# A change to a kernel

A Trainium2 kernel in raw Bass. Each change is traced through the code before it is run; then its result is given, and at the end why.

## The inputs

From the reference program:

~~~python
kernel_name = 'mk_flamingo_gated_d2_seqx_r4_d0dbe0'
~~~

The reference program's inputs, by name, type and shape:

~~~text
x: float32 [4, 512, 512]
ctx_512: float32 [4, 512, 128]
g_xattn: float32 [2]
g_ffn: float32 [2]
L0_ffn_w_gate: float32 [512, 8]
L0_ffn_w_gate_up: float32 [8, 512, 512]
L0_ffn_w_down: float32 [8, 256, 512]
L0_ffn_w_sh_gate_up: float32 [512, 2048]
L0_ffn_w_sh_down: float32 [1024, 512]
L1_ffn_gate_w: float32 [512, 32]
L1_ffn_wg: float32 [32, 512, 192]
L1_ffn_wu: float32 [32, 512, 192]
L1_ffn_wd: float32 [32, 192, 512]
L1_ffn_sg: float32 [512, 384]
L1_ffn_su: float32 [512, 384]
L1_ffn_sd: float32 [384, 512]
~~~

## The kernel

This version passes the check below. Parts that the changes do not touch are left out, as marked.

~~~python
from contextlib import ExitStack
import concourse.bass as bass
from concourse import mybir
ALU = mybir.AluOpType
ACT = mybir.ActivationFunctionType
AX = mybir.AxisListType
F32 = mybir.dt.float32
F32R = mybir.dt.float32r
I32 = mybir.dt.int32
P = 128
B, S, H = 4, 512, 512
TOK = B * S
TT = TOK // P
TPB = S // P
QH, KVH = 32, 8
D = H // QH
# ... lines 17 to 21 left out
LAG_MAX, LAG_NEG, LAG_EXP, LAG_OUT = 1, 2, 3, 4
TURN_NEG_AT, TURN_OUT_AT, TURN_AT, PV_AT = 1, 3, (6, 7, 10, 12), 2
COPY_OUT_AT, COPY_NEG_AT, COPY_TURN_AT, SCALE_AT = 1, 2, (4, 5, 6, 7), 4
def make_attention(nc, layer, t):
    x = t["x"]
    with ExitStack() as ctx:
        def sb(name, shape, dt=F32):
            return ctx.enter_context(nc.sbuf_tensor(f"{name}_{layer}", shape, dt))
        def sem(name):
            return t["sem"]("attn_" + name)
# ... lines 32 to 53 left out
        ctx_loaded, gate_loaded = sem("ctx_loaded"), sem("gate_loaded")
        x_loaded = [sem(f"x_loaded_{b}") for b in range(B)]
        ln_stats, ln_var, ln_rstd, ln_done = sem("ln_stats"), sem("ln_var"), sem("ln_rstd"), sem("ln_done")
        gate_ready, ctx_sorted, pool_set, filled = sem("gate_ready"), sem("ctx_sorted"), sem("pool_set"), sem("filled")
        q_hi, k_hi, stacked = sem("q_hi"), sem("k_hi"), sem("stacked")
        turned, turn_copied = sem("turned"), sem("turn_copied")
        max_scored, max_taken = sem("max_scored"), sem("max_taken")
        neg_hi, neg_split, neg_turned, neg_copied = sem("neg_hi"), sem("neg_split"), sem("neg_turned"), sem("neg_copied")
        neg_placed = [sem("neg_placed_even"), sem("neg_placed_odd")]
        scored, exped, v_ready, pv_done = sem("scored"), sem("exped"), sem("v_ready"), sem("pv_done")
        out_copied, out_turned = sem("out_copied"), sem("out_turned")
        recip_raw, recip_ready, out_read, x_added = sem("recip_raw"), sem("recip_ready"), sem("out_read"), sem("x_added")
# ... lines 66 to 79 left out
        def _(sp):
# ... lines 81 to 90 left out
            def step(it, k):
                u = stage(it, k, LAG_NEG)
                if u is None:
                    return
                par, slot = (k - LAG_NEG) % 2, (k - LAG_NEG) % RING
                sp.wait_ge(neg_copied, u + 1)
                for part in range(2):
                    dst = 48 + part
                    sp.dma_start(q_turned[dst:P:64, slot, :, :].bitcast(F32),
                                 neg_rows[part * G:(part + 1) * G, par, :].bitcast(F32)).then_inc(neg_placed[par], 16)
            steps(sp, step)
        @block.gpsimd
        def _(pool):
# ... lines 104 to 113 left out
            def stack(it, k):
# ... lines 115 to 123 left out
                pool.tensor_copy(q[:, :, 0:3:2, :], qx[:, :, None, :].to_broadcast([P, TPB * G, 2, D])).then_inc(q_hi, 1)
                pool.tensor_copy(kk[:, :, 4:6, :], kx[:, :, None, :].to_broadcast([P, TPB, 2, D])).then_inc(k_hi, 1)
# ... lines 126 to 155 left out
            def step(it, k):
                if isinstance(it, int) and it == 0 and k < B - 1:
                    root(k + 1)
                elif isinstance(it, int) and it == 0:
                    pool.wait_ge(ln_done, TT)
                put_v(it, k)
                stack(it, k + 1)
                add_x(it, k)
                if isinstance(it, int) and it == UNITS and k >= 1:
                    root(k - 1, B)
            steps(pool, step)
        @block.tensor
        def _(pe):
# ... lines 169 to 213 left out
            def score_for_max(it, k, c, h):
# ... lines 215 to 220 left out
                first = isinstance(it, int) and it + k - LAG_MAX == 0
# ... lines 222 to 225 left out
            def score_for_exp(it, k, c, pair):
# ... lines 227 to 232 left out
                first = isinstance(it, int) and it + k - lag == 0
# ... lines 234 to 240 left out
            def probs_times_v(it, k, c):
# ... lines 242 to 244 left out
                first = isinstance(it, int) and it + k - LAG_EXP == 0
# ... lines 246 to 254 left out
            def step(it, k):
                for slot in range(TPB * G):
                    c, h = slot // G, slot % G
                    if h == PV_AT:
                        probs_times_v(it, k, c)
                    score_for_max(it, k, c, h)
                    if slot == TURN_NEG_AT:
                        turn_neg(it, k)
                    if slot == TURN_OUT_AT:
                        turn_out(it, k)
                    for n in range(4):
                        if slot == TURN_AT[n]:
                            turn_q_or_k(it, k, n)
                    if h % 2 == 0:
                        score_for_exp(it, k, c + 1, h // 2)
            steps(pe, step)
        @block.scalar
        def _(act):
# ... lines 273 to 275 left out
            for b in range(B):
                ins = act.activation(ctx_unit[:, b * KVH:(b + 1) * KVH, :, :].rearrange("p g c d -> p c g d"),
                                     ctx_tok[:, b * TPB:(b + 1) * TPB, :].rearrange("p c (g d) -> p c g d", g=KVH),
                                     ACT.Copy)
            ins.then_inc(ctx_sorted, 1)
            def copy_neg(it, k):
                if (u := stage(it, k, LAG_NEG)) is None:
                    return
                act.wait_ge(neg_turned, u + 1)
                if not isinstance(it, int) or it + k - LAG_NEG >= 2:
                    par = (k - LAG_NEG) % 2
                    act.wait_ge(neg_placed[par], 16 * u + (0 if par == 0 else -16))
                act.activation(neg_rows[:, (k - LAG_NEG) % 2, :], turn_ps[0:2 * G, :], ACT.Copy).then_inc(neg_copied, 1)
            def copy_turned(it, k, n):
                if stage(it, k, 0) is None:
                    return
                act.wait_ge(turned, 4 * it + 4 * k + n + 1)
                if n == 0 and (not isinstance(it, int) or it + k >= RING):
                    act.wait_ge(pv_done, 4 * it + 4 * (k - RING + 1))
                dst = (q_turned if n < 2 else k_turned)[:, k, n % 2, :]
                act.activation(dst, turn_ps[:], ACT.Copy).then_inc(turn_copied, 1)
            def exp(it, k, c, pair):
                if (u := stage(it, k, LAG_EXP)) is None:
                    return
                first = isinstance(it, int) and it + k - LAG_EXP == 0
                act.wait_ge(scored, 2 * TPB * u + 2 * c + pair + 1)
                if not (first and c < 2):
                    act.wait_ge(pv_done, TPB * u + (c - 1))
                act.activation(probs[:, c % 2, pair, :, :], score_ps[:, pair, :, :], ACT.Exp,
                               scale=float(D) ** -0.5).then_inc(exped, 1)
            def copy_out(it, k):
                if (u := stage(it, k, LAG_OUT)) is None:
                    return
                act.wait_ge(pv_done, TPB * u + TPB)
                if not (isinstance(it, int) and it + k - LAG_OUT == 0):
                    act.wait_ge(out_turned, u + 0)
                act.activation(out_rows[:], out_ps[:], ACT.Copy).then_inc(out_copied, 1)
            def step(it, k):
                for n in range(2 * TPB):
                    exp(it, k, n // 2, n % 2)
                    if n == COPY_OUT_AT:
                        copy_out(it, k)
                    if n == COPY_NEG_AT:
                        copy_neg(it, k)
                    for turn in range(4):
                        if n == COPY_TURN_AT[turn]:
                            copy_turned(it, k, turn)
            steps(act, step)
        @block.vector
        def _(dve):
# ... lines 326 to 331 left out
            def moments(b, n=0):
# ... lines 333 to 340 left out
                dve.tensor_scalar(var, var, EPS, None, ALU.add).then_inc(ln_var, 1)
# ... lines 342 to 352 left out
            def take_max(it, k, c, heads):
                if (u := stage(it, k, LAG_MAX)) is None:
# ... lines 355 to 361 left out
            def split_neg(it, k):
                if (u := stage(it, k, LAG_MAX)) is None:
# ... lines 364 to 366 left out
                if not isinstance(it, int) or it + k - LAG_MAX >= 2:
# ... lines 368 to 373 left out
            def scale_out(it, k):
                if (u := stage(it, k, LAG_OUT)) is None:
# ... lines 376 to 378 left out
                if not (isinstance(it, int) and it + k - LAG_OUT == 0):
# ... lines 380 to 384 left out
                if not (isinstance(it, int) and it + k - LAG_OUT == 0):
                    dve.wait_ge(x_added, u + 0)
                dve.tensor_tensor(scaled[:], turned_out[:, :, 0:D],
                                  recip[:, :, None].to_broadcast([P, TPB * G, D]), ALU.mult).then_inc(out_read, 1)
            def step(it, k):
                if isinstance(it, int) and it == 0 and k < B - 1:
                    layernorm(k + 1)
                if isinstance(it, int) and it == UNITS and k >= 1:
                    dve.wait_ge(x_added, KVH * k)
                    moments(k - 1, B)
                for n in range(TPB * G):
                    take_max(it, k, n // G, (n % G,))
                    if n == SCALE_AT:
                        scale_out(it, k)
                split_neg(it, k)
            steps(dve, step)
# ... lines 401 to 407 stand in the diff
    HC = H // P
    FC = FS // P
    FK = 2
    FW = F // FK
# ... lines 412 to 417 left out
    with ExitStack() as ctx:
        def sb(name, shape, dt=F32):
            return ctx.enter_context(nc.sbuf_tensor(f"{name}_f{layer}", shape, dt))
        def sem(name):
            return t["sem"]("ffn_" + name)
        def soft_sem(name):
            return t["soft_sems"][layer][name]
        def dram(name, shape, dt=F32):
            return nc.dram_tensor(f"{name}_f{layer}", shape, dt, kind="Internal").ap()
# ... lines 427 to 433 stand in the diff
        x_parts = sb("x_parts", [P, 2, HC, S], F32R)
        w_router = sb("w_router", [P, HC, E])
        logits_T = sb("logits_T", [E, S])
        logits = sb("logits", [P, TT, E])
# ... lines 438 to 440 left out
            tile_hot = first_use.enter_context(nc.sbuf_tensor(f"tile_hot_f{layer}", [P, HOTS, 3, P], F32R))
        w_gu = sb("w_gu", [P, 2, HC, 2 * F])
        w_dn = sb("w_dn", [FW, 2, FK, H])
        zero_tile = sb("zero_tile", [P, H])
# ... lines 445 to 451 stand in the diff
        stat1, stat2 = sb("stat1", [P, TT]), sb("stat2", [P, TT])
        expert_base = sb("expert_base", [P, E])
        token_i, tile_i, count_i = sb("token_i", [P, TT], I32), sb("tile_i", [P, 1], I32), sb("count_i", [P, P], I32)
        token_f, tile_f, spare_f, count_f = sb("token_f", [P, TT]), sb("tile_f", [P, 1]), sb("spare_f", [P, 1]), sb("count_f", [P, P])
        code_i, part_i = sb("code_i", [P, TT, K], I32), sb("part_i", [P, TT, K], I32)
        slot_of, tile_of = sb("slot_of", [P, TT, K]), sb("tile_of", [P, TT, K])
        entry = sb("entry", [P, TT, K, 3], F32R)
        entry_w = sb("entry_w", [P, TT])
        tri, ones_m = sb("tri", [P, P]), sb("ones_m", [P, P])
# ... lines 461 to 470 stand in the diff
                return first_use.enter_context(nc.sbuf_tensor(f"{name}_f{layer}", shape, F32))
            w_sh_gate, w_sh_up = sb_first("w_sh_gate", [P, HC, FS]), sb_first("w_sh_up", [P, HC, FS])
            w_sh_down = sb_first("w_sh_down", [P, FC, H])
# ... lines 474 to 480 left out
        ln_stats, ln_var, ln_rstd, ln_done = sem("ln_stats"), sem("ln_var"), sem("ln_rstd"), sem("ln_done")
        weights_in, spare_stored, const_set = (sem(n) for n in ("weights_in", "spare_stored", "const_set"))
        router_in = sem("router_in")
        xh_stored = [sem("xh_stored_even"), sem("xh_stored_odd")]
        xt_turned, xt_copied, lT_done, lT_copied, l_turned, logits_in = (sem(n) for n in
            ("xt_turned", "xt_copied", "lT_done", "lT_copied", "l_turned", "logits_in"))
        shifted, activated, chain = sem("shifted"), sem("activated"), sem("chain")
        mask_ready, ranked, ranks_read, y0_added = sem("mask_ready"), sem("ranked"), sem("ranks_read"), sem("y0_added")
        sched_ready, sched_out, sched_in = sem("sched_ready"), sem("sched_out"), sem("sched_in")
        places_ready, slot_hot_made, tile_hot_made, hot_used = (sem(n) for n in
            ("places_ready", "slot_hot_made", "tile_hot_made", "hot_used"))
        table_ready = sem("table_ready")
        gu_done, silu_done, h_done, y_done, y_read = (sem(n) for n in ("gu_done", "silu_done", "h_done", "y_done", "y_read"))
        acc_set, expert_w = sem("acc_set"), sem("expert_w")
        in_cols, gathered, xg_turned, xg_copied = sem("in_cols"), [soft_sem("gathered_a"), soft_sem("gathered_b")], sem("xg_turned"), sem("xg_copied")
        egu_done, esilu_done, eh_done, eh_turned, eh_copied, ey_done, ey_copied = (sem(n) for n in
            ("egu_done", "esilu_done", "eh_done", "eh_turned", "eh_copied", "ey_done", "ey_copied"))
        gu_hi_done, gu_split, dn_hi_done, dn_split, xg_hi, eh_hi = (sem(n) for n in
# ... lines 499 to 508 stand in the diff
            sp.dma_start(w_router[:], t["w_router"].rearrange("(c p) e -> p c e", p=P)).then_inc(router_in, 16)
            sp.wait_ge(const_set, ZEROED)
            sp.dma_start(xh_rows[TOK:ROWS, :], zero_tile[:]).then_inc(spare_stored, 16)
            sp.dma_start(acc_rows[TOK:ROWS, :], zero_tile[:]).then_inc(acc_set, 16)
# ... lines 513 to 525 left out
            sp.wait_ge(sched_ready, 1)
            sp.dma_start(sched_dram, sched_i[:]).then_inc(sched_out, 16)
            sp.wait_ge(sched_out, 16)
            sp.dma_start(sched[0:1, 0:P, :].rearrange("a i c -> a (i c)"),
                         sched_dram.rearrange("(a i) c -> a (i c)", a=1)).then_inc(sched_in, 16)
            sp.wait_ge(y0_added, TPB)
            sp.dma_start(acc_rows[0:S, :].rearrange("(n p) d -> p n d", p=P), x[:, 0:TPB, :]).then_inc(acc_set, 16)
            for b in range(1, B):
                sp.wait_ge(y_read, TPB * b + TPB)
                sp.dma_start(acc_rows[b * S:(b + 1) * S, :].rearrange("(n p) d -> p n d", p=P),
# ... lines 536 to 539 left out
            with sp.Fori(1, E // 2) as pair:
                for half in range(2):
                    e = pair * 2 + half
                    sp.wait_ge(expert_w, 48 * e)
                    sp.nop(nofuse=True)
                    sp.wait_ge(gu_split, 2 * e - 2)
                    sp.nop(nofuse=True)
                    sp.wait_ge(dn_split, e - 1)
# ... lines 548 to 554 stand in the diff
                sp.wait_ge(result_out, 16)
        @block.gpsimd
        def _(pool):
            pool.wait_ge(ln_var, 1)
            pool.tensor_tensor(out=rstd[:, TT - TPB:TT], in0=mean_var[:, TT - TPB:TT, 1], in1=minus_half[:, TT - TPB:TT],
                               op=ALU.pow).then_inc(ln_rstd, 1)
            pool.memset(zero_tile[:], 0.0).then_inc(const_set, 1)
            pool.iota(tile_i[:], pattern=[[0, 1]], base=0, channel_multiplier=1).then_inc(const_set, 1)
            pool.iota(token_i[:], pattern=[[P, TT]], base=1, channel_multiplier=1).then_inc(const_set, 1)
            pool.iota(count_i[:], pattern=[[1, P]], base=0, channel_multiplier=0).then_inc(const_set, 1)
            pool.memset(tri[:], 1.0).then_inc(const_set, 1)
            pool.memset(ones_m[:], 1.0).then_inc(const_set, 1)
            pool.memset(ones_e[:], 1.0).then_inc(const_set, 1)
            pool.memset(reset_e[:], 1.0).then_inc(const_set, 1)
            pool.memset(reset_t[:], 1.0).then_inc(const_set, 1)
# ... lines 570 to 576 stand in the diff
            pool.affine_select(out=tri[:], in_=tri[:], compare_op=ALU.is_gt, fill=0.0, base=0,
# ... lines 578 to 584 stand in the diff
            pool.wait_ge(const_set, CONSTS)
            for f in range(FC):
                pool.wait_ge(silu_done, f + 1)
                pool.tensor_tensor(out=h_T[:, f, :], in0=silu_T[:, f % NBK, :], in1=h_T[:, f, :], op=ALU.mult
# ... lines 589 to 595 left out
            def add_y0(c):
                pool.wait_ge(y_read, c + 1)
                pool.tensor_tensor(out=x[:, c, :], in0=x[:, c, :], in1=y0(c), op=ALU.add).then_inc(y0_added, 1)
# ... lines 599 to 602 left out
                add_y0(c)
            for n in range(HOTS, PAIRS):
                slot_one_hot(n)
            pool.wait_ge(table_ready, 1)
# ... lines 607 to 652 stand in the diff
            def turn_batch(b):
                for c in range(TPB):
                    pe.wait_ge(ln_done, TPB * b + c + 1)
                    if not isinstance(b, int) or TPB * b + c >= 2:
                        pe.wait_ge(xt_copied, TPB * b + (c - 1))
                    for d in range(HC):
                        mm = pe.transpose(bank[:, c % 2, d * P:(d + 1) * P],
                                          xh[:, b % 2, c, d * P:(d + 1) * P], ident[:])
                    mm.then_inc(xt_turned, 1)
            def logits_batch(b):
                pe.wait_ge(router_in, 16)
                pe.wait_ge(xt_copied, TPB * b + TPB)
                if not isinstance(b, int) or b >= 1:
                    pe.wait_ge(lT_copied, b + 0)
                for d in range(HC):
                    mm = pe.matmul(bank[0:E, 2, :], w_router[:, d, :], xT[:, d, bass.ds(b * S, S)],
                                   start=(d == 0), stop=(d == HC - 1))
                mm.then_inc(lT_done, 1)
            def turn_logits(b):
                pe.wait_ge(lT_copied, b + 1)
                if not isinstance(b, int) or b >= 1:
                    pe.wait_ge(logits_in, b + 0)
                pe.nop(nofuse=True)
                for c in range(TPB):
                    mm = pe.transpose(bank[:, 3, c * E:(c + 1) * E], logits_T[:, c * P:(c + 1) * P], ident[0:E, 0:E])
# ... lines 678 to 690 left out
            def rank():
                pe.wait_ge(mask_ready, 1)
                pe.wait_ge(const_set, CONSTS)
                for o, m in ((6, tri), (7, ones_m)):
                    mm = pe.matmul(bank[:, o, 0:TT * E], m[:], mask[:].rearrange("p t e -> p (t e)"), start=True, stop=True)
                mm.then_inc(ranked, 1)
            def table_sum(n):
                pe.wait_ge(slot_hot_made, n + 1)
                pe.wait_ge(tile_hot_made, n + 1)
                mm = pe.matmul(bank[:, TABLE_BANK, 0:3 * P], slot_hot[:, n % HOTS, :],
# ... lines 701 to 703 left out
            def shared_gu(g, f):
# ... lines 705 to 707 left out
                for w, o in ((w_sh_gate, 0), (w_sh_up, 1)):
# ... lines 709 to 711 left out
                    for d in range(HC):
                        if g == 0:
                            mm = pe.matmul(bank[:, 2 * (n % NBK) + o, :], w[:, d, f * P:(f + 1) * P],
                                           xT[:, d, 0:S], start=(d == 0), stop=(d == HC - 1))
                            continue
                        for j, (w_part, x_part) in enumerate(PRODUCTS):
                            mm = pe.matmul(bank[:, 2 * (n % NBK) + o, :], w_sh_parts[:, o, w_part, d, :],
# ... lines 719 to 723 left out
                            elif d == HC - 1 and j == 2:
# ... lines 725 to 729 left out
            def shared_group(g):
# ... lines 731 to 737 left out
                for c in range(TPB):
                    if g > 0 or c >= 2:
                        pe.wait_ge(y_read, TPB * g + (c - 1))
                    for f in range(FC):
                        mm = pe.matmul(bank[:, 6 + c % 2, :], h_T[:, f, c * P:(c + 1) * P], w_sh_down[:, f, :],
# ... lines 743 to 747 left out
            def turn_x(i, half):
                if isinstance(i, int):
                    pe.wait_ge(gathered[half], 16 * (i // 2 + 1))
                else:
                    pe.wait_ge(gathered[half], 8 * i + (16 if half == 0 else 8))
                if not isinstance(i, int) or i >= 1:
                    pe.wait_ge(xg_copied, i + 0)
                for d in range(HC):
                    mm = pe.transpose(bank[:, 6, d * P:(d + 1) * P], xg[:, half, d * P:(d + 1) * P], ident[:])
                mm.then_inc(xg_turned, 1)
            def gate_up(i, half, e):
                pe.wait_ge(gu_split, 2 * e + 2)
                pe.wait_ge(xg_copied, i + 1)
                if not isinstance(i, int) or i >= 2:
                    pe.wait_ge(eh_done, i + (-1))
                n, par = 0, pe.snap(e % 2)
                for d in range(HC):
                    for x_part, w_part in PRODUCTS:
                        mm = pe.matmul(bank[:, half, 0:2 * F], xg_T[:, half, x_part, d, :],
                                       w_gu_parts[:, bass.ds(par, 1), w_part, d, :].rearrange("p a f -> p (a f)"),
# ... lines 768 to 770 left out
            def turn_h(i, half):
                pe.wait_ge(eh_done, i + 1)
                if not isinstance(i, int) or i >= 1:
# ... lines 774 to 777 left out
            def down(i, half, e, before=None):
                pe.wait_ge(eh_copied, i + 1)
                if before is not None:
                    pe.wait_ge(ey_copied, before)
                elif not isinstance(i, int) or i >= 2:
                    pe.wait_ge(ey_copied, i + (-1))
# ... lines 784 to 796 left out
            def step(i, half):
                e_down, e_next = expert_of(i - 2), expert_of(i + 1)
                turn_h(i - 1, 1 - half)
                turn_x(i + 2, half)
                down(i - 2, half, e_down)
                gate_up(i + 1, 1 - half, e_next)
            pe.wait_ge(sched_in, 16)
            turns = pe.value_load(turns_i[0:1, 0:1], min_val=4, max_val=64)
# ... lines 805 to 812 left out
            step(2, 0)
            turn_pairs = pe.value_load(turns_i[0:1, 3:4], min_val=1, max_val=31)
            with pe.Fori(0, turn_pairs) as pair:
                for i in range(3, 7):
                    step(pair * 4 + i, i % 2)
            left_over = pe.value_load(turns_i[0:1, 4:5], min_val=0, max_val=1)
            left_from = pe.value_load(turns_i[0:1, 5:6], min_val=4, max_val=124)
            with pe.If(left_over != 0):
                step(left_from + 3, 1)
                step(left_from + 4, 0)
            turn_h(turns * 2, 0)
            down(turns * 2 - 1, 1, expert_of(turns * 2 - 1), last_tiles(2))
            down(turns * 2, 0, expert_of(turns * 2), last_tiles(1))
        @block.scalar
        def _(act):
            def copy_batch(b):
                for c in range(TPB):
                    act.wait_ge(xt_turned, TPB * b + c + 1)
                    act.activation(xT[:, :, bass.ds(b * S + c * P, P)], bank[:, c % 2, :].rearrange("p (d m) -> p d m", d=HC),
                                   ACT.Copy).then_inc(xt_copied, 1)
            def copy_logits_T(b):
# ... lines 834 to 836 left out
                act.activation(logits_T[:], bank[0:E, 2, :], ACT.Copy).then_inc(lT_copied, 1)
            def copy_logits(b):
                act.wait_ge(l_turned, b + 1)
                act.activation(logits[:, b * TPB:(b + 1) * TPB, :].rearrange("p t e -> p (t e)"),
                               bank[:, 3, 0:TPB * E], ACT.Copy).then_inc(logits_in, 1)
# ... lines 842 to 851 left out
            if layer == 0:
                act.wait_ge(shifted, 1)
                act.activation(prob[:], above[:], ACT.Exp).then_inc(activated, 1)
# ... lines 855 to 857 left out
            def shared_x_hi(g):
                act.wait_ge(gu_done, g * FC)
                act.activation(x_parts[:, 0, :, :], xT[:, :, g * S:(g + 1) * S], ACT.Copy).then_inc(sx_hi, 1)
            def shared_w_hi(n):
                f = n % FC
                for o, w in ((0, w_sh_gate), (1, w_sh_up)):
                    act.wait_ge(gate_done if o == 0 else gu_done, n)
                    act.activation(w_sh_parts[:, o, 0, :, :], w[:, :, f * P:(f + 1) * P], ACT.Copy).then_inc(sw_hi, 1)
            def shared_silu(g, f):
# ... lines 867 to 870 left out
                if g == 0:
                    act.activation(h_T[:, f, :], bank[:, 2 * (n % NBK) + 1, :], ACT.Copy)
                act.activation(silu_T[:, n % NBK, :], bank[:, 2 * (n % NBK), :], ACT.Silu).then_inc(silu_done, 1)
# ... lines 874 to 879 left out
            for c in range(TPB):
                act.wait_ge(y_done, c + 1)
                act.activation(y0(c), bank[:, 6 + c % 2, :], ACT.Copy, scale=gate[:, 0:1]).then_inc(y_read, 1)
# ... lines 883 to 890 left out
            def split_of(i):
                return act.value_load(sched[0:1, bass.ds(i, 1), 1:2].rearrange("a i c -> a (i c)"), min_val=0, max_val=E - 1)
            def gu_hi(e, piece):
                act.wait_ge(expert_w, 48 * e + 48)
                par = e % 2 if isinstance(e, int) else act.snap(e % 2)
                rows = slice(piece * HC // 2, (piece + 1) * HC // 2)
                act.activation(w_gu_parts[:, bass.ds(par, 1), 0, rows, :].rearrange("p a d f -> p (a d f)"),
                               w_gu[:, bass.ds(par, 1), rows, :].rearrange("p a d f -> p (a d f)"), ACT.Copy
                               ).then_inc(gu_hi_done, 1)
            def dn_hi(e):
                par = e % 2 if isinstance(e, int) else act.snap(e % 2)
                act.activation(w_dn_parts[:, bass.ds(par, 1), 0, :, :].rearrange("p a f h -> p (a f h)"),
                               w_dn[:, bass.ds(par, 1), :, :].rearrange("p a f h -> p (a f h)"), ACT.Copy).then_inc(dn_hi_done, 1)
            def x_hi(i, half):
                act.wait_ge(xg_turned, i + 1)
                if not isinstance(i, int) or i >= 2:
                    act.wait_ge(egu_done, i + (-1))
                act.activation(xg_T[:, half, 0, :, :].rearrange("p d m -> p (d m)"), bank[:, 6, :], ACT.Copy).then_inc(xg_hi, 1)
            def h_hi(i, half, before=None):
                act.wait_ge(eh_turned, i + 1)
                if before is not None:
                    act.wait_ge(ey_done, before)
                elif not isinstance(i, int) or i >= 2:
                    act.wait_ge(ey_done, i + (-1))
                act.activation(hg_T[:, half, 0, :, :].rearrange("p f m -> p (f m)"), bank[0:FW, 7, 0:FK * P], ACT.Copy
                               ).then_inc(eh_hi, 1)
            def silu(i, half):
                act.wait_ge(egu_done, i + 1)
                if not isinstance(i, int) or i >= 2:
                    act.wait_ge(eh_done, i + (-1))
# ... lines 921 to 933 stand in the diff
                    gu_hi(late, 1)
                silu(i, half)
                h_hi(i - 1, 1 - half)
                x_hi(i + 2, half)
                e = split_of(i)
                with act.If(e != 0):
                    gu_hi(e, 0)
                y_out(i - 2, half)
                with act.If(late != 0):
                    dn_hi(late)
# ... lines 944 to 948 left out
            turns = act.value_load(turns_i[0:1, 0:1], min_val=4, max_val=64)
# ... lines 950 to 962 left out
            step(2, 0)
            with act.Fori(1, turns) as turn:
                step(turn * 2 + 1, 1)
                step(turn * 2 + 2, 0)
# ... lines 967 to 973 stand in the diff
            for i in last:
                dve.bn_stats(stats[:, i, :], x[:, i, :]).then_inc(ln_stats, 1)
            dve.wait_ge(ln_stats, TPB)
            for i in last:
                dve.bn_aggr(mean_var[:, i, :], stats[:, i, :]).then_inc(ln_stats, 1)
            dve.wait_ge(ln_stats, 2 * TPB)
            dve.tensor_scalar(mean_var[:, TT - TPB:TT, 1], mean_var[:, TT - TPB:TT, 1], EPS, None, ALU.add).then_inc(ln_var, 1)
# ... lines 981 to 988 left out
            count = [0]
            def then(ins, signal=None, value=None):
                if signal is not None:
                    ins.then_inc(signal, 1)
                    dve.wait_ge(signal, value)
                    return
                count[0] += 1
                ins.then_inc(chain, 1)
                dve.wait_ge(chain, count[0])
            def over_e(a):
                return a[:, :, None].to_broadcast([P, TT, E])
            dve.wait_ge(const_set, CONSTS)
            if layer == 0:
                dve.wait_ge(logits_in, B)
                then(dve.tensor_reduce(stat1[:], logits[:], AX.X, ALU.max))
                dve.tensor_tensor(above[:], logits[:], over_e(stat1), ALU.subtract).then_inc(shifted, 1)
                dve.wait_ge(activated, 1)
                then(dve.tensor_reduce(stat1[:], prob[:], AX.X, ALU.add))
# ... lines 1007 to 1013 left out
            kth = top[:, :, K - 1:K].to_broadcast([P, TT, E])
            then(dve.tensor_tensor(above[:], prob[:], kth, ALU.is_gt))
            then(dve.tensor_tensor(tied[:], prob[:], kth, ALU.is_equal))
            then(dve.tensor_reduce(stat1[:], above[:], AX.X, ALU.add))
            then(dve.tensor_scalar(stat1[:], stat1[:], -1.0, float(K), ALU.mult, ALU.add))
            flat = "p t e -> p (t e)"
            then(dve.tensor_tensor_scan(tmp[:].rearrange(flat), reset_e[:].rearrange(flat), tied[:].rearrange(flat), 0.0,
                                        ALU.mult, ALU.add))
            then(dve.tensor_tensor(tmp[:], tmp[:], over_e(stat1), ALU.is_le))
            then(dve.tensor_tensor(tied[:], tied[:], tmp[:], ALU.mult))
            dve.tensor_tensor(mask[:], above[:], tied[:], ALU.add).then_inc(mask_ready, 1)
            then(dve.tensor_reduce(stat1[:], top[:, :, 0:K], AX.X, ALU.add))
            if layer == 1:
                then(dve.tensor_scalar(stat1[:], stat1[:], 1e-20, None, ALU.add))
            then(dve.reciprocal(stat2[:], stat1[:]))
            then(dve.tensor_scalar(stat2[:], stat2[:], gate[:, 0:1], None, ALU.mult))
            then(dve.tensor_tensor(weight[:], prob[:], over_e(stat2), ALU.mult))
            dve.wait_ge(ranked, 1)
            then(dve.tensor_copy(total_t[:], bank[:, 7, 0:TT * E].rearrange("p (t e) -> p e t", t=TT)), ranks_read, 1)
            flat_t = "p e t -> p (e t)"
# ... lines 1034 to 1040 stand in the diff
            then(dve.tensor_scalar(tiles_f[:], cnt_i[:], 1.0, None, ALU.max))
# ... lines 1042 to 1048 stand in the diff
            then(ins)
            then(dve.tensor_scalar(code_i[:], top_rows[:, :, 0:K], -1.0, None, ALU.add))
            then(dve.tensor_scalar(part_i[:], code_i[:], P - 1, None, ALU.bitwise_and))
            dve.tensor_copy(slot_of[:], part_i[:]).then_inc(places_ready, 1)
            then(dve.tensor_scalar(code_i[:], code_i[:], P.bit_length() - 1, None, ALU.logical_shift_right))
            then(dve.tensor_copy(tile_of[:], code_i[:]))
            then(dve.tensor_copy(entry[:, :, :, 0], token_f[:, :, None].to_broadcast([P, TT, K])))
            for k in range(K):
                then(dve.tensor_tensor(tmp[:], row1[:], top_rows[:, :, k:k + 1].to_broadcast([P, TT, E]), ALU.is_equal))
                then(dve.tensor_tensor(tmp[:], tmp[:], weight[:], ALU.mult))
                then(dve.tensor_reduce(entry_w[:], tmp[:], AX.X, ALU.add))
# ... lines 1060 to 1062 left out
            then(dve.tensor_scalar(before[:], ends_f[:], tile_f[:, 0:1], None, ALU.is_le))
            then(dve.tensor_tensor(before_n[:], before[:], tiles_f[:], ALU.mult))
            then(dve.tensor_reduce(ncol[:, 0:1], before[:], AX.X, ALU.add))
            then(dve.tensor_reduce(ncol[:, 1:2], before_n[:], AX.X, ALU.add))
            then(dve.tensor_scalar(next_e[:], ncol[:, 0:1], 1.0, None, ALU.add))
            then(dve.tensor_scalar(has_next[:], next_e[:], float(E), None, ALU.is_lt))
            then(dve.tensor_tensor(next_e[:], next_e[:], has_next[:], ALU.mult))
            then(dve.tensor_tensor(has_next[:], ncol[:, 1:2], tile_f[:], ALU.is_equal))
            then(dve.tensor_tensor(sched_f[:, 1:2], next_e[:], has_next[:], ALU.mult))
            then(dve.tensor_scalar(sched_f[:, 0:1], ncol[:, 0:1], float(E - 1), None, ALU.min))
            then(dve.tensor_scalar(turns_i[:, 0:1], ends_i[:, E - 1:E], 1, None, ALU.logical_shift_right))
            then(dve.tensor_scalar(turns_i[:, 1:2], turns_i[:, 0:1], 2.0, -1.0, ALU.mult, ALU.add))
            then(dve.tensor_scalar(turns_i[:, 2:3], turns_i[:, 0:1], 2.0, -2.0, ALU.mult, ALU.add))
            then(dve.tensor_scalar(turns_i[:, 3:4], turns_i[:, 0:1], -1.0, None, ALU.add))
# ... lines 1077 to 1083 stand in the diff
                    dve.wait_ge(hot_used, n - HOTS + 1)
                dve.scalar_tensor_tensor(tile_hot[:, n % HOTS, :, :], count_f[:, None, :].to_broadcast([P, 3, P]),
                                         tile_of[:, i, k:k + 1],
                                         entry[:, i, k, :, None].bitcast(F32).to_broadcast([P, 3, P]),
                                         ALU.is_equal, ALU.mult).then_inc(tile_hot_made, 1)
            def hots_of(n, o):
                first = ((n - FC) * 2 + o) * 3 * HC
                return range(min(PAIRS, first // EVERY), min(PAIRS, (first + 3 * HC) // EVERY))
# ... lines 1092 to 1100 left out
            def finish_table():
                dve.wait_ge(hot_used, PAIRS)
                part = tmp[:].rearrange("p t e -> p (t e)")[:, 0:P]
                then(dve.scalar_tensor_tensor(part, bank[:, TABLE_BANK, 0:P], 0.5, spare_f[:].to_broadcast([P, P]),
                                              ALU.is_lt, ALU.mult))
                then(dve.scalar_tensor_tensor(table_sb[:, 0:P, 0], bank[:, TABLE_BANK, 0:P], -1.0, part, ALU.add, ALU.add))
                then(dve.tensor_copy(table_sb[:, 0:P, 1], bank[:, TABLE_BANK, P:2 * P]))
                dve.tensor_tensor(table_sb[:, 0:P, 1], table_sb[:, 0:P, 1], bank[:, TABLE_BANK, 2 * P:3 * P], ALU.add
# ... lines 1109 to 1112 left out
            for n in range(FC, B * FC):
# ... lines 1114 to 1122 left out
                dve.tensor_tensor(h_T[:, f, :], silu_T[:, n % NBK, :], bank[:, 2 * (n % NBK) + 1, :], ALU.mult
# ... lines 1124 to 1132 left out
                for c in range(TPB):
# ... lines 1134 to 1137 left out
                    dve.scalar_tensor_tensor(xc, bank[:, 6 + c % 2, :], gate[:, 0:1], xc, ALU.mult, ALU.add).then_inc(y_read, 1)
            def split_of(i):
                return dve.value_load(sched[0:1, bass.ds(i, 1), 1:2].rearrange("a i c -> a (i c)"), min_val=0, max_val=E - 1)
            def gu_lo(e, piece):
                dve.wait_ge(gu_hi_done, 2 * e + (piece + 1))
                par = e % 2 if isinstance(e, int) else dve.snap(e % 2)
                rows = slice(piece * HC // 2, (piece + 1) * HC // 2)
                parts = w_gu_parts[:, bass.ds(par, 1), :, rows, :].rearrange("p a s d f -> p (a s) (d f)")
                dve.tensor_tensor(parts[:, 1, :], w_gu[:, bass.ds(par, 1), rows, :].rearrange("p a d f -> p (a d f)"),
                                  parts[:, 0, :].bitcast(F32), ALU.subtract).then_inc(gu_split, 1)
            def dn_lo(e):
                dve.wait_ge(dn_hi_done, e + 1)
                par = e % 2 if isinstance(e, int) else dve.snap(e % 2)
                parts = w_dn_parts[:, bass.ds(par, 1), :, :, :].rearrange("p a s f h -> p (a s) (f h)")
                dve.tensor_tensor(parts[:, 1, :], w_dn[:, bass.ds(par, 1), :, :].rearrange("p a f h -> p (a f h)"),
                                  parts[:, 0, :].bitcast(F32), ALU.subtract).then_inc(dn_split, 1)
            def x_lo(i, half):
                dve.wait_ge(xg_hi, i + 1)
                dve.tensor_tensor(xg_T[:, half, 1, :, :].rearrange("p d m -> p (d m)"), bank[:, 6, :],
                                  xg_T[:, half, 0, :, :].rearrange("p d m -> p (d m)").bitcast(F32), ALU.subtract
                                  ).then_inc(xg_copied, 1)
            def h_lo(i, half):
                dve.wait_ge(eh_hi, i + 1)
                dve.tensor_tensor(hg_T[:, half, 1, :, :].rearrange("p f m -> p (f m)"), bank[0:FW, 7, 0:FK * P],
                                  hg_T[:, half, 0, :, :].rearrange("p f m -> p (f m)").bitcast(F32), ALU.subtract
                                  ).then_inc(eh_copied, 1)
            def times_up(i, half):
                dve.wait_ge(esilu_done, i + 1)
                if not isinstance(i, int) or i >= 2:
                    dve.wait_ge(eh_turned, i + (-1))
                dve.tensor_tensor(h_tok[:, half, :], silu_g[:, half, :], bank[:, half, F:2 * F], ALU.mult).then_inc(eh_done, 1)
            def step(i, half):
                late = split_of(i - 1)
                with dve.If(late != 0):
                    gu_lo(late, 1)
                times_up(i, half)
                h_lo(i - 1, 1 - half)
                x_lo(i + 2, half)
                e = split_of(i)
                with dve.If(e != 0):
                    gu_lo(e, 0)
                with dve.If(late != 0):
                    dn_lo(late)
# ... lines 1181 to 1184 left out
            turns = dve.value_load(turns_i[0:1, 0:1], min_val=4, max_val=64)
# ... lines 1186 to 1198 left out
            step(2, 0)
            with dve.Fori(1, turns) as turn:
                step(turn * 2 + 1, 1)
                step(turn * 2 + 2, 0)
            h_lo(turns * 2, 0)
    return acc_rows
# ... lines 1205 to 1207 left out
def build_program(nc, arg, out):
    with ExitStack() as ctx:
# ... lines 1210 to 1218 left out
        soft_sems = [{name: ctx.enter_context(nc.semaphore(f"{name}_{layer}")) for name in SOFT_SEMS}
                     for layer in range(2)]
        sems = {}
        def sem(name):
            if name not in sems:
                sems[name] = ctx.enter_context(nc.semaphore(name))
            return sems[name]
# ... lines 1226 to 1236 left out
        shared = {"sem": sem, "soft_sems": soft_sems, "x": x, "ident": ident, "ident_r": ident_r, "gates": gates,
# ... lines 1238 to 1272 left out
~~~

## The check

Each version is built for the chip and then run in the instruction-level simulator with its race detector on. The run must end, and the outputs must be finite and agree with the reference within bounds. A version can fail by a data race, a semaphore race, a deadlock, NaN or inf, wrong values, a read of memory that it has not written, or a refusal by the build. The simulator fills memory that was never written with NaN and refuses most reads of bytes that still belong to an earlier tile.

## Change 1, to the kernel above

~~~diff
--- before.py
+++ after.py
@@ -401,7 +401,7 @@
             dve.wait_ge(x_added, UNITS)
 SCHED = P + 8
 PRODUCTS = ((0, 0), (0, 1), (1, 0))
-SOFT_SEMS = ("gathered_a", "gathered_b", "accumulated")
+SOFT_SEMS = ("gathered_a", "gathered_b", "accumulated_a", "accumulated_b")
 def make_ffn(nc, layer, t):
     x, gate = t["x"], t["gates"][:, 1:2]
     E, F, FS, K = t["E"], t["F"], t["FS"], t["K"]
@@ -427,7 +427,7 @@
         bank = ctx.enter_context(nc.psum_tensor(f"bank_f{layer}", [P, 8, 512], F32))
         xh_rows = dram("xh_rows", (ROWS, H))
         acc_rows = dram("acc_rows", (ROWS, H))
-        sched_dram = dram("sched_dram", (P, 2), I32)
+        sched_dram = dram("sched_dram", (P, 4), I32)
         stats, mean_var, rstd, minus_half = t["stats"], t["mean_var"], t["rstd"], t["minus_half"]
         with ExitStack() as first_use:
             xh = first_use.enter_context(nc.sbuf_tensor(f"xh_f{layer}", [P, 2, TPB, H], F32))
@@ -445,7 +445,6 @@
         table_sb = sb("table_sb", [P, SCHED, 2])
         prob, above, tied, tmp, weight, mask, row1 = (sb(n, [P, TT, E]) for n in
             ("prob", "above", "tied", "tmp", "weight", "mask", "row1"))
-        rank_f = sb("rank_f", [P, TT, E])
         reset_e = sb("reset_e", [P, TT, E])
         reset_t, total_t, cum_t = sb("reset_t", [P, E, TT]), sb("total_t", [P, E, TT]), sb("cum_t", [P, E, TT])
         top, top_rows = sb("top", [P, TT, 8]), sb("top_rows", [P, TT, 8])
@@ -461,10 +460,9 @@
         cnt_i, tiles_f, ends_f, ends_i = sb("cnt_i", [P, E], I32), sb("tiles_f", [P, E]), sb("ends_f", [P, E]), sb("ends_i", [P, E], I32)
         ones_e, before, before_n = sb("ones_e", [P, E]), sb("before", [P, E]), sb("before_n", [P, E])
         ncol, next_e, has_next = sb("ncol", [P, 2]), sb("next_e", [P, 1]), sb("has_next", [P, 1])
-        sched_f, sched_i, turns_i = sb("sched_f", [P, 2]), sb("sched_i", [P, 2], I32), sb("turns_i", [P, 6], I32)
-        sched = sb("sched", [1, SCHED, 2], I32)
+        sched_f, sched_i, turns_i = sb("sched_f", [P, 2]), sb("sched_i", [P, 4], I32), sb("turns_i", [P, 6], I32)
+        sched = sb("sched", [1, SCHED, 4], I32)
         idx_in, idx_out = sb("idx_in", [P, 2], I32), sb("idx_out", [P, 2], I32)
-        w_out = sb("w_out", [P, 2])
         xg, y_tok = sb("xg", [P, 2, H]), sb("y_tok", [P, 2, H])
         with ExitStack() as first_use:
             def sb_first(name, shape):
@@ -499,10 +497,11 @@
             ("gu_hi_done", "gu_split", "dn_hi_done", "dn_split", "xg_hi", "eh_hi"))
         sx_hi, sx_split, sw_hi, sw_split = sem("sx_hi"), sem("sx_split"), sem("sw_hi"), sem("sw_split")
         gate_done = sem("gate_done")
-        out_cols, accumulated, result_out = sem("out_cols"), soft_sem("accumulated"), sem("result_out")
+        out_cols, result_out = sem("out_cols"), sem("result_out")
+        accumulated = [soft_sem("accumulated_a"), soft_sem("accumulated_b")]
         def y0(c):
             return (y_tok if c < 2 else xg)[:, c % 2, :]
-        ZEROED, CONSTS = 12, 20
+        ZEROED, CONSTS = 13, 21
         block = ctx.enter_context(nc.Block())
         @block.sync
         def _(sp):
@@ -548,7 +547,9 @@
                     sp.nop(nofuse=True)
                     load_expert(e, half)
             turns = sp.value_load(turns_i[0:1, 0:1], min_val=4, max_val=64)
-            sp.wait_ge(accumulated, turns * 32 + 16)
+            sp.wait_ge(accumulated[0], turns * 16 + 16)
+            sp.nop(nofuse=True)
+            sp.wait_ge(accumulated[1], turns * 16)
             sp.nop(nofuse=True)
             if layer == 1:
                 sp.dma_start(t["out"], acc_rows[0:TOK, :]).then_inc(result_out, 16)
@@ -570,7 +571,8 @@
             pool.memset(table_sb[:, P:SCHED, 1:2], 0.0).then_inc(const_set, 1)
             pool.memset(sched[0:1, P:SCHED, 0:1], E - 1).then_inc(const_set, 1)
             pool.memset(sched[0:1, P:SCHED, 1:2], 0).then_inc(const_set, 1)
-            pool.wait_ge(const_set, 12)
+            pool.memset(sched[0:1, P:SCHED, 2:4], 16).then_inc(const_set, 1)
+            pool.wait_ge(const_set, ZEROED)
             pool.tensor_copy(tile_f[:], tile_i[:]).then_inc(const_set, 1)
             pool.tensor_copy(token_f[:], token_i[:]).then_inc(const_set, 1)
             pool.tensor_copy(count_f[:], count_i[:]).then_inc(const_set, 1)
@@ -578,7 +580,7 @@
                                pattern=[[1, P]], channel_multiplier=-1).then_inc(const_set, 1)
             pool.memset(reset_e[:, :, 0:1], 0.0).then_inc(const_set, 1)
             pool.memset(reset_t[:, :, 0:1], 0.0).then_inc(const_set, 1)
-            pool.wait_ge(const_set, 18)
+            pool.wait_ge(const_set, 19)
             pool.tensor_scalar(spare_f[:], tile_f[:], float(TOK + 1), None, ALU.add).then_inc(const_set, 1)
             pool.tensor_scalar(table_sb[:, P:SCHED, 0], zero_tile[:, 0:SCHED - P], tile_f[:, 0:1], float(TOK),
                                ALU.add, ALU.add).then_inc(const_set, 1)
@@ -607,46 +609,68 @@
             pool.wait_ge(spare_stored, 16)
             for half in range(2):
                 pool.wait_ge(xh_stored[half], 16 * (B // 2))
-            def gather(i, half):
+            def take_rows(i, half):
                 pool.tensor_copy(idx_in[:, half:half + 1], table_sb[:, bass.ds(i, 1), 0:1].rearrange("p a c -> p (a c)")
                                  ).then_inc(in_cols, 1)
+            def gather(i, half):
                 pool.wait_ge(in_cols, i + 1)
                 pool.nop(nofuse=True)
                 pool.indirect_dma_start(xg[:, half, :], None, xh_rows,
                                         bass.IndirectOffsetOnAxis(ap=idx_in[:, half:half + 1], axis=0)
                                         ).then_inc(gathered[half], 16)
-            def scatter(i, half, first=False):
-                pool.tensor_copy(w_out[:, half:half + 1], table_sb[:, bass.ds(i, 1), 1:2].rearrange("p a c -> p (a c)")
-                                 ).then_inc(out_cols, 1)
+            def put_rows(i, half):
                 pool.tensor_copy(idx_out[:, half:half + 1], table_sb[:, bass.ds(i, 1), 0:1].rearrange("p a c -> p (a c)")
                                  ).then_inc(out_cols, 1)
-                pool.wait_ge(out_cols, 2 * i + 2)
+            def landed(i, half):
+                return pool.value_load(sched[0:1, bass.ds(i, 1), 2 + half:3 + half].rearrange("a i c -> a (i c)"),
+                                       min_val=16, max_val=16 * (P // 2))
+            def scatter(i, half, before):
+                pool.wait_ge(out_cols, i + 1)
                 pool.wait_ge(ey_copied, i + 1)
-                if not first:
-                    pool.wait_ge(accumulated, 16 * i)
+                for sem_half, count in enumerate(before):
+                    pool.wait_ge(accumulated[sem_half], count)
+                    pool.nop(nofuse=True)
+                pool.indirect_dma_start(acc_rows, bass.IndirectOffsetOnAxis(ap=idx_out[:, half:half + 1], axis=0),
+                                        y_tok[:, half, :], None, compute_op=ALU.add).then_inc(accumulated[half], 16)
+            def step(i, half, before=None):
+                pool.wait_ge(gathered[half], 8 * i + (32 - 8 * half))
                 pool.nop(nofuse=True)
-                pool.indirect_dma_start(acc_rows, bass.IndirectOffsetOnAxis(ap=idx_out[:, half:half + 1], axis=0),
-                                        y_tok[:, half, :], None, compute_op=ALU.add).then_inc(accumulated, 16)
-            def step(i, half):
-                pool.wait_ge(xg_turned, i + 2)
-                gather(i + 3, 1 - half)
-                scatter(i - 2, half)
+                take_rows(i + 4, half)
+                if not isinstance(i, int) or i >= 4:
+                    pool.wait_ge(accumulated[half], 8 * i + (-16 - 8 * half))
+                    pool.nop(nofuse=True)
+                put_rows(i - 2, half)
+                pool.wait_ge(xg_turned, i + 3)
+                gather(i + 4, half)
+                scatter(i - 2, half, before if before is not None else (landed(i - 2, 0), landed(i - 2, 1)))
             pool.wait_ge(sched_in, 16)
             turns = pool.value_load(turns_i[0:1, 0:1], min_val=4, max_val=64)
-            gather(0, 0)
-            gather(1, 1)
-            for i in (2, 3, 4, 5):
-                pool.wait_ge(xg_turned, i - 1)
+            for i in range(7):
+                if i >= 2:
+                    pool.wait_ge(gathered[i % 2], 16 * (i // 2))
+                take_rows(i, i % 2)
+                if i >= 2:
+                    pool.wait_ge(xg_turned, i - 1)
                 gather(i, i % 2)
+            put_rows(0, 0)
             pool.wait_ge(acc_set, 16 * (B + 1))
-            scatter(0, 0, first=True)
-            with pool.Fori(1, turns) as turn:
+            scatter(0, 0, ())
+            step(3, 1, (16,))
+            step(4, 0, (16, 16))
+            with pool.Fori(2, turns) as turn:
                 step(turn * 2 + 1, 1)
                 step(turn * 2 + 2, 0)
-            scatter(pool.value_load(turns_i[0:1, 1:2], min_val=7, max_val=127), 1)
-            scatter(turns * 2, 0)
-            for half in range(2):
-                pool.wait_ge(gathered[half], turns * 16 + 32)
+            i = pool.value_load(turns_i[0:1, 1:2], min_val=7, max_val=127)
+            pool.wait_ge(accumulated[1], pool.value_load(turns_i[0:1, 2:3], min_val=6, max_val=126) * 8)
+            pool.nop(nofuse=True)
+            put_rows(i, 1)
+            scatter(i, 1, (landed(i, 0), landed(i, 1)))
+            pool.wait_ge(accumulated[0], turns * 16)
+            pool.nop(nofuse=True)
+            put_rows(turns * 2, 0)
+            scatter(turns * 2, 0, (landed(turns * 2, 0), landed(turns * 2, 1)))
+            pool.wait_ge(gathered[0], turns * 16 + 48)
+            pool.wait_ge(gathered[1], turns * 16 + 32)
         @block.tensor
         def _(pe):
             ident = t["ident"]
@@ -921,13 +945,12 @@
                 act.activation(silu_g[:, half, :], bank[:, half, 0:F], ACT.Silu).then_inc(esilu_done, 1)
             def y_out(i, half, before=None):
                 act.wait_ge(ey_done, i + 1)
-                act.wait_ge(out_cols, 2 * i + 2)
                 if before is not None:
-                    act.wait_ge(accumulated, 16 * before)
+                    act.wait_ge(accumulated[half], 8 * before)
                 elif not isinstance(i, int) or i >= 2:
-                    act.wait_ge(accumulated, 16 * i + (-16))
-                act.activation(y_tok[:, half, :], bank[:, 2 + half, :], ACT.Copy, scale=w_out[:, half:half + 1]
-                               ).then_inc(ey_copied, 1)
+                    act.wait_ge(accumulated[half], 8 * i + (-8 * half))
+                act.activation(y_tok[:, half, :], bank[:, 2 + half, :], ACT.Copy,
+                               scale=table_sb[:, bass.ds(i, 1), 1:2].rearrange("p a c -> p (a c)")).then_inc(ey_copied, 1)
             def step(i, half):
                 late = split_of(i - 1)
                 with act.If(late != 0):
@@ -967,7 +990,7 @@
             last = act.value_load(turns_i[0:1, 1:2], min_val=7, max_val=127)
             h_hi(turns * 2, 0, last)
             y_out(turns * 2 - 1, 1, act.value_load(turns_i[0:1, 2:3], min_val=6, max_val=126))
-            y_out(turns * 2, 0, last)
+            y_out(turns * 2, 0)
         @block.vector
         def _(dve):
             last = range(TT - TPB, TT)
@@ -1034,7 +1057,7 @@
             then(dve.tensor_tensor_scan(cum_t[:].rearrange(flat_t), reset_t[:].rearrange(flat_t), total_t[:].rearrange(flat_t),
                                         0.0, ALU.mult, ALU.add))
             then(dve.tensor_tensor(total_t[:], cum_t[:], total_t[:], ALU.subtract))
-            then(dve.tensor_tensor(rank_f[:], bank[:, 6, 0:TT * E].rearrange("p (t e) -> p t e", t=TT),
+            then(dve.tensor_tensor(above[:], bank[:, 6, 0:TT * E].rearrange("p (t e) -> p t e", t=TT),
                                    total_t[:].rearrange("p e t -> p t e"), ALU.add), ranks_read, 2)
             then(dve.tensor_scalar(cnt_i[:], cum_t[:, :, TT - 1], float(P - 1), None, ALU.add))
             then(dve.tensor_scalar(cnt_i[:], cnt_i[:], P.bit_length() - 1, None, ALU.logical_shift_right))
@@ -1042,7 +1065,7 @@
             then(dve.tensor_tensor_scan(ends_f[:], ones_e[:], tiles_f[:], 0.0, ALU.mult, ALU.add))
             then(dve.tensor_tensor(expert_base[:], ends_f[:], tiles_f[:], ALU.subtract))
             then(dve.tensor_scalar(expert_base[:], expert_base[:], float(P), 1.0, ALU.mult, ALU.add))
-            then(dve.tensor_tensor(row1[:], rank_f[:], expert_base[:, None, :].to_broadcast([P, TT, E]), ALU.add))
+            then(dve.tensor_tensor(row1[:], above[:], expert_base[:, None, :].to_broadcast([P, TT, E]), ALU.add))
             then(dve.tensor_tensor(row1[:], row1[:], mask[:], ALU.mult))
             for i in range(TT):
                 ins = dve.max(top_rows[:, i, :], row1[:, i, :])
@@ -1077,7 +1100,11 @@
             then(dve.tensor_scalar(turns_i[:, 3:4], turns_i[:, 3:4], 1, None, ALU.logical_shift_right))
             then(dve.tensor_scalar(turns_i[:, 4:5], turns_i[:, 0:1], 1, 1, ALU.bitwise_and, ALU.bitwise_xor))
             then(dve.tensor_scalar(turns_i[:, 5:6], turns_i[:, 0:1], 2.0, -4.0, ALU.mult, ALU.add))
-            dve.tensor_copy(sched_i[:], sched_f[:]).then_inc(sched_ready, 1)
+            then(dve.tensor_scalar(sched_i[:, 2:3], ncol[:, 1:2], 1.0, None, ALU.add))
+            then(dve.tensor_copy(sched_i[:, 3:4], ncol[:, 1:2]))
+            then(dve.tensor_scalar(sched_i[:, 2:4], sched_i[:, 2:4], 1, 4, ALU.logical_shift_right, ALU.logical_shift_left))
+            then(dve.tensor_scalar(sched_i[:, 2:4], sched_i[:, 2:4], 16.0, None, ALU.max))
+            dve.tensor_copy(sched_i[:, 0:2], sched_f[:]).then_inc(sched_ready, 1)
             def tile_one_hot(n):
                 k, i = n // TT, n % TT
                 if n >= HOTS:
~~~

### Trace

1. The hunks in order.
- `SOFT_SEMS`: `accumulated` becomes `accumulated_a` and `accumulated_b`.
- `sched_dram`, `sched_i`, `sched` widen from 2 to 4 columns; `rank_f` and `w_out` are removed.
- `ZEROED, CONSTS` go from 12, 20 to 13, 21; one more memset on `sched[0:1, P:SCHED, 2:4]`; the second wait goes from 18 to 19.
- SP waits on both `accumulated` halves at the end.
- Pool: `gather` and `scatter` split into `take_rows`/`gather` and `put_rows`/`scatter`; gathers run to `i + 4`; `landed` reads wait values from `sched`.
- ACT `y_out`: drops the `out_cols` wait, waits on `accumulated[half]`, takes `scale` from `table_sb` at a dynamic offset.
- DVE: `above` replaces `rank_f`; `sched_i[:, 2:4]` is computed from `ncol[:, 1:2]`.

2. Constants. Before the first wait: `zero_tile`, three iotas, five memsets (9), `table_sb`, three `sched` memsets: 13. Six further instructions give 19, two more give 21. All counts match. `sched` rows 0:P come from the DMA with all four columns, rows P:SCHED from the memsets.

3. `above` reuse. Its last earlier reader is `dve.tensor_tensor(mask[:], above[:], tied[:], ALU.add).then_inc(mask_ready, 1)`. The new write comes after `dve.wait_ge(ranked, 1)`, and `rank()` waits on `mask_ready`. The Exp read is covered by `dve.wait_ge(activated, 1)`. The readers are finished before the overwrite.

4. `sched_i`. The four new instructions are each chained by `then`, and the last copy, which raises `sched_ready`, is issued after them. Let s = `ncol[:, 1]`, the first tile of tile i's expert. Column 2 is 16·ceil(s/2), column 3 is 16·floor(s/2), both at least 16. These are the counts of even and odd tiles below s, so a scatter waits for all tiles of earlier experts. Tiles of one expert hold disjoint token slots.

5. Can the floor of 16 deadlock? Scatter 0 waits for nothing, scatter 1 for `accumulated[0] >= 16`, scatter 2 for (16, 16). From tile 3 on, tiles 0 and 1 have been issued, and s ≤ i names only earlier tiles. Every `landed` value is reachable.

6. Are the `accumulated` waits unambiguous? In `step(i, half)` scatter i−2 is preceded by `accumulated[half] >= 8*i − 16 − 8*half`. For i=4: 16, tile 0. For i=5: 16, tile 1. For i=6: 32, tiles 0 and 2. So each half has at most one scatter in flight, and each multiple of 16 names one DMA. The epilogue waits 8·(2T−2) = 16(T−1), odd tiles 1..2T−3, and 16T, even tiles 0..2T−2. SP's totals, 16T+16 and 16T, match T+1 even and T odd scatters.

7. Gathers. The prologue issues 0..6; `step(3)` issues 7, `step(4)` 8, the last step 2T+4. The wait in `step`: i=3 gives 48, gathers 1, 3, 5 done before `idx_in[:, 1]` is rewritten for 7; i=4 gives 64, gathers 0..6. Final waits: even 0..2T+4 are T+3 gathers, 16T+48; odd 1..2T+3 are T+2, 16T+32. Tile 2T+4 ≤ 132 lies inside SCHED = 136.

8. Does `pool.wait_ge(xg_turned, i + 3)` close a cycle? `step(3)` needs turns 0..5; PE's `step(3)` runs `turn_x(5)`, after `down(0)`, which needs no scatter. Generally pool `step(i)` needs `turn_x(i+2)` in PE `step(i)`, which comes before `down(i-2)`. Earlier, `down(i-3)` needs `ey_copied >= i-4`, so `y_out(i-5)`, which needs scatter i−7, issued in an earlier pool step. The last step needs `turn_x(2T+2)`, which PE's `step(2T, 0)` issues. The prologue's `xg_turned >= 5` needs PE `step(2)`, which needs gather 4 only. The PE prologue lines 805 to 812 are left out. No cycle appears in the printed lines.

9. `y_out`. Wait `8*i − 8*half`: i=2 gives 16 (tile 0), i=3 gives 16 (tile 1); scatter i−2 has finished reading `y_tok[:, half]`. The last calls: 8·(2T−2) on half 1, and 16T on half 0. The `table_sb` read follows `ey_done`, which descends from gather i, after `pool.wait_ge(table_ready, 1)`. A per-partition fp32 SBUF pointer is a legal `scale`, as the Trainium skill's "ScalarE: Activation LUTs" page states; a register offset on it is not addressed there.

10. Which scatters can now overlap, and do they share rows? Before, `pool.wait_ge(accumulated, 16 * i)` put every scatter after the one before it. Now scatter i waits for i−2 and for earlier experts only, so scatters i−1 and i overlap when they belong to one expert, or both lie past the last expert.

11. The row indices of empty slots. `finish_table` writes column 0 as `bank − 1 + part`, with `part = (bank < 0.5) * spare_f` and `spare_f = tile_f + TOK + 1`. An empty slot in partition p gets row TOK + p, independent of the tile. Every tile with an empty slot at p accumulates into `acc_rows[TOK + p]`.

12. Within one expert slots fill in rank order, so only its last tile has empty slots; the tile before it is full. That pair shares no row. Across experts the `landed` wait orders them.

13. Tiles past the end. Let N = `ends[E-1]` and T = N >> 1. Scatters run over tiles 0..2T, real tiles are 0..N−1. If N is odd, 2T = N−1 and all are real. If N is even, tile 2T = N is one padding tile: `before` is all ones, s = N, so `landed` gives 16·N/2 = 16T on both halves. That covers even tiles 0..2T−2 and odd tiles 1..2T−1, so it follows every real scatter. If there are at most 64 + E tiles, the index stays under P. Only one padding tile exists, so no two spare-row scatters overlap.

14. The early scatters. Scatter 3 with s ≤ 1 waits (16, 16) plus tile 1; it may overlap scatter 2 only when s ≤ 2, that is the same expert, since s = 3 gives `accumulated[0] >= 32`. Scatter 2 is fully ordered. An expert with zero tokens still has one tile, from `max(…, 1.0)`, and is ordered like any other expert.

15. `idx_out` rewrites. `put_rows(1, 1)` in `step(3)` is the first write of that column; later ones follow the wait of step 6. `out_cols >= i + 1` counts one copy per tile in order, as does `in_cols`. Two overlapping scatters read different columns of `idx_out` and halves of `y_tok`.

16. Weighing. Counts, wait values and spare-row sharing close on printed lines. The riskiest new access is the pair of accumulating DMAs in flight on `acc_rows`, which the Trainium skill's "DMA: Bandwidth & Descriptors" page calls lossy on shared bytes; it is closed by `pool.wait_ge(accumulated[sem_half], count)` with the `landed` values, since overlapping tiles hold disjoint rows. The remaining risk is a race report on that pair or a refusal of the dynamic `scale`. The forecast is a pass.

Verdict before the run: it passes the check (chance of passing: 66 in 100).

### Result

The version passed the check. It also gave the right result on a Trainium2 chip.

## Why change 1 passed

A near version failed with a data race:

~~~text
RaceCondition: Single-core race (core 0)
WRITE(idx_in_f0) without proper synchronization with prior op READ(idx_in_f0) that updates gathered_a_0 to 16, but this WRITE only waited on gathered_a_0 >= 0.
Prior Instruction I-3018 :  PL DMACopy out=[dt.float32@xg_f0_set:[[1024, 128], [1, 512]]] in=[dt.float32@xh_rows_f0_set:[[512, 2176], [1, 512]], dt.int32@idx_in_f0_set:[[2, 128], [1, 1]], R[Pool_last_index_3016]] queue=qPoolDynamic mode=Copy oob_is_err=True cce_op=AluOpType.bypass single_packet=False ant_dge_precooked=False  update:S[gathered_a_0]+=16
[cut]
~~~

From that version to this one (the hunks that bear on the fault; 3 others are left out):

~~~diff
--- before.py
+++ after.py
@@ -634,22 +634,26 @@
                                         y_tok[:, half, :], None, compute_op=ALU.add).then_inc(accumulated[half], 16)
             def step(i, half, before=None):
+                pool.wait_ge(gathered[half], 8 * i + (32 - 8 * half))
+                pool.nop(nofuse=True)
+                take_rows(i + 4, half)
+                if not isinstance(i, int) or i >= 4:
+                    pool.wait_ge(accumulated[half], 8 * i + (-16 - 8 * half))
+                    pool.nop(nofuse=True)
+                put_rows(i - 2, half)
                 pool.wait_ge(xg_turned, i + 3)
                 gather(i + 4, half)
-                take_rows(i + 6, half)
                 scatter(i - 2, half, before if before is not None else (landed(i - 2, 0), landed(i - 2, 1)))
-                put_rows(i, half)
             pool.wait_ge(sched_in, 16)
             turns = pool.value_load(turns_i[0:1, 0:1], min_val=4, max_val=64)
-            for i in range(9):
-                if i >= 4:
-                    pool.wait_ge(xg_turned, i - 3)
+            for i in range(7):
                 if i >= 2:
-                    gather(i - 2, i % 2)
+                    pool.wait_ge(gathered[i % 2], 16 * (i // 2))
                 take_rows(i, i % 2)
-                if i < 2:
-                    put_rows(i, i)
+                if i >= 2:
+                    pool.wait_ge(xg_turned, i - 1)
+                gather(i, i % 2)
+            put_rows(0, 0)
             pool.wait_ge(acc_set, 16 * (B + 1))
             scatter(0, 0, ())
-            put_rows(2, 0)
             step(3, 1, (16,))
             step(4, 0, (16, 16))
~~~

The weakest place is `idx_in`. It has one column per half, written by `take_rows` and read by the indirect DMA in `gather`. The rule comes from the message: a write to `idx_in` must follow the completion increment of the DMA that reads it. The Trainium skill's "DMA: Bandwidth & Descriptors" page agrees that the completion semaphore is the ordering a kernel author has.

In the near version the prologue trip i=2 issues `gather(0, 0)` and then `take_rows(2, 0)` with no wait between them. I-3018 is that first even gather, since it takes `gathered_a_0` to 16. The write, likely `take_rows(2, 0)`, had waited only for 0. Its `step` has the same shape, `gather(i + 4, half)` followed by `take_rows(i + 6, half)`; the message does not report that pair.

This version puts `pool.wait_ge(gathered[i % 2], 16 * (i // 2))` before `take_rows`: 16 at i=2 (gather 0) and 48 at i=6 (gathers 0, 2, 4). In `step`, `8 * i + (32 - 8 * half)` gives 48 at i=3 (gathers 1, 3, 5) and 64 at i=4 (gathers 0, 2, 4, 6).

In the kernel before the change the copy sat inside `gather`, behind `pool.wait_ge(xg_turned, i - 1)` in the prologue from i=2 and `pool.wait_ge(xg_turned, i + 2)` in `step`, and `turn_x` waits on `gathered`.

The trace in hindsight. Steps 6, 7 and 10 to 14 decided it, and apart from step 13's tile bound their counts hold on recount (48, 64, 16T+48, 16T+32). Step 7 checked the `idx_in` wait in `step` but not the prologue's `16 * (i // 2)`, the line the near version's race turns on. Step 16 ranked the `acc_rows` pair as riskiest instead.

Step 13's "at most 64 + E tiles" is wrong for layer 1: the bound is K·TOK/P + E, and K, which is not printed, is 6 there. Step 8 rested on the left-out PE prologue. The pass settles both doubts of step 16 for these inputs: the register-offset `scale` built, and no race was reported on `acc_rows`. No run on another routing is shown.

To carry over. When the copy that fills an indirect DMA's index column is moved away from that DMA, check that each rewrite of the column follows the completion count of the last DMA that read it. Count the prologue trips as well as the loop body.
